# A change to a kernel

A Trainium2 kernel in raw Bass. Each change is traced through the code before it is run; then its result is given, and at the end why.

## The inputs

The reference program's inputs, by name, type and shape:

~~~text
L0_attn_X: float32 [8, 256, 256]
L0_attn_Wq: float32 [256, 256]
L0_attn_bq: float32 [256]
L0_attn_Wk: float32 [256, 256]
L0_attn_bk: float32 [256]
L0_attn_Wv: float32 [256, 256]
L0_attn_bv: float32 [256]
L0_attn_Wo: float32 [256, 256]
L0_attn_bo: float32 [256]
L0_ffn_gate_w: float32 [14, 256]
L0_ffn_cls_w: float32 [14, 256]
L0_ffn_extra_scale: float32 [14]
L0_ffn_extra_bias: float32 [14]
L0_ffn_wg: float32 [14, 176, 256]
L0_ffn_wu: float32 [14, 176, 256]
L0_ffn_wd: float32 [14, 256, 176]
L0_ffn_sg: float32 [352, 256]
L0_ffn_su: float32 [352, 256]
L0_ffn_sd: float32 [256, 352]
L0_c: float32 [8, 256]
L0_wmod: float32 [256, 1536]
~~~

## The kernel

This version passes the check below. Parts that the changes do not touch are left out, as marked.

~~~python
from contextlib import ExitStack
import concourse.bass as bass
import concourse.mybir as mybir
import numpy as np
F32, F32R, I32, U32 = mybir.dt.float32, mybir.dt.float32r, mybir.dt.int32, mybir.dt.uint32
ACT = mybir.ActivationFunctionType
ALU = mybir.AluOpType
AX = mybir.AxisListType
ds = bass.ds
P = 128
BATCH, SEQ, HID = 8, 256, 256
HEADS, HDIM = 16, 16
T = BATCH * SEQ
TILES = T // P
TPB = SEQ // P
KC = HID // P
EXPERTS, INTER, SHARED = 14, 176, 352
HALF = INTER // 2
HPAD = 96
BLOCKS = (2 * T + EXPERTS * (P - 1)) // P
SLOTS = BLOCKS * P
EARLY_SUMS = BATCH - 2
assert 4 * (EARLY_SUMS + 1) <= BLOCKS
CHUNK = 512
CT = CHUNK // P
CHUNKS = T // CHUNK
TABLE_PARTS = 4
PARTS = 3 * HDIM
STACK = PARTS + 2
ROWS_OF = 64
PAIRS = HEADS // 2
STACKS = 4
LEAD = 23
MOVED = 6 * 16
EPS = 1e-5
HEAD = 4
ROUTED = 6
SHARED_ROWS = [P, P, SHARED - 2 * P]
X_CHUNKS = ((0, 2), (2, 4), (4, 8), (8, 16))
X_CHUNK_OF = (0, 1, 2, 2, 3, 3, 3, 3)
def adaln_block(nc, x_d, bqk_d, wq_d, wk_d, wv_d, bv_d, wo_d, bo_d, route_d, escale_d, ebias_d,
                wgu_d, wd_d, sgu_d, sd_d, ct_d, wmod_d, out_d):
    mod_scr = nc.dram_tensor("mod_scr", (BATCH, 4 * HID), F32, kind="Internal").ap()
    h2_rows = nc.dram_tensor("h2_rows", (T, HID), F32, kind="Internal").ap()
    chosen = nc.dram_tensor("chosen", (1 + 2 * T + SLOTS, HID), F32, kind="Internal").ap()
    ctx = ExitStack()
    phase1, phase2 = ExitStack(), ExitStack()
    def sb(name, shape, dt=F32, where=None):
        return (where or ctx).enter_context(nc.sbuf_tensor(name, shape, dt))
    def flag(name):
        return ctx.enter_context(nc.semaphore(name))
    with ctx:
        x = sb("x", [P, TILES, HID])
        h2 = sb("h2", [P, TILES, HID])
        ident = sb("ident", [P, P])
        with nc.sbuf_tensor("at_pos", [P, 2 * TILES, P], F32R) as at_pos:
            with nc.sbuf_tensor("in_block", [P, 2 * TILES, BLOCKS + 1], F32R) as in_block:
                pass
        mod3 = sb("mod3", [P, BATCH, 3, HID])
        gates = sb("gates", [P, BATCH, HID])
        stats = sb("stats", [P, TILES, 6])
        mv = sb("mv", [P, TILES, 2])
        rstd = sb("rstd", [P, TILES])
        neghalf = sb("neghalf", [P, TILES])
        route_w = sb("route_w", [P, KC, 2 * EXPERTS])
        sd = sb("sd", [P, 3, HID])
        h2Ta = sb("h2Ta", [P, KC, T // 2])
        lg = sb("lg", [P, TILES, 2 * EXPERTS])
        escale = sb("escale", [P, EXPERTS])
        ebias = sb("ebias", [P, EXPERTS])
        def sb1(name, shape, dt=F32):
            return sb(name, shape, dt, phase1)
        stacks = [sb1(f"{side}st{i}", [P, PAIRS, SEQ], F32R) for i in range(STACKS) for side in "qk"]
        qst, kst = stacks[0::2], stacks[1::2]
        probs = sb1("probs", [P, 8, TPB, SEQ])
        vst = [sb1(f"vst{i}", [P, TPB, HEADS, 32]) for i in range(3)]
        wq, wk, wv, wo = (sb1(n, [P, KC, HID]) for n in ("wq", "wk", "wv", "wo"))
        wmod = probs[:].rearrange("p j t q -> p (j t q)")[:, 0:KC * 6 * HID].rearrange("p (k n) -> p k n", k=KC)
        ct = sb1("ct", [P, KC, BATCH])
        esc = sb1("esc", [P, KC, BATCH])
# ... lines 81 to 89 left out
        bob = sb1("bob", [P, HID])
        z1 = sb1("z1", [P, TPB, HID])
        hT = [sb1(f"hT{i}", [P, KC, SEQ]) for i in range(2)]
        qk_hi = sb1("qk_hi", [P, 4, SEQ], F32R)
        qk_lo = sb1("qk_lo", [P, 4, SEQ], F32R)
        mx = [sb1(f"mx{i}", [P, TPB, HEADS]) for i in range(2)]
        mrow = sb1("mrow", [HEADS, 2, SEQ], F32R)
        OT = sb1("OT", [P, 4, SEQ])
        rs = sb1("rs", [P, TPB, HEADS])
        On = sb1("On", [P, TPB, HID])
        OnT = sb1("OnT", [P, KC, SEQ])
        att = sb1("att", [P, TPB, HID])
        phase1.close()
        def sb2(name, shape, dt=F32):
            return sb(name, shape, dt, phase2)
        sgT = [sb2(f"sgT{i}", [P, 3, CHUNK]) for i in range(2)]
        sup = [sb2(f"sup{i}", [P, CHUNK]) for i in range(2)]
        phase3 = ExitStack()
        h2Tb = sb("h2Tb", [P, KC, T // 2], F32, phase3)
        sgu = sb("sgu", [P, KC, 2 * SHARED], F32, phase3)
        phase3.close()
        hb = [sb2(f"hb{i}", [P, HID]) for i in range(4)]
        hbT = [sb2(f"hbT{i}", [P, KC, P]) for i in range(2)]
        bsil = [sb2(f"bsil{i}", [P, INTER]) for i in range(2)]
        hg = [sb2(f"hg{i}", [P, 2, HPAD]) for i in range(2)]
        hgT = [sb2(f"hgT{i}", [HPAD, 2, P]) for i in range(2)]
        ob = [sb2(f"ob{i}", [P, HID]) for i in range(4)]
        wgu = sb2("wgu", [P, KC, EXPERTS, 2 * INTER])
        wd = sb2("wd", [HPAD, 2, EXPERTS, HID])
        zsh = sb2("zsh", [P, TILES, HID])
        r3 = [sb2(f"r{i}", [P, TILES, EXPERTS]) for i in range(7)]
        c1 = [sb2(f"c{i}", [P, TILES]) for i in range(5)]
        iotaf = sb2("iotaf", [P, EXPERTS])
        masks = sb2("masks", [P, TILES + 1, EXPERTS], F32R)
        tri = sb2("tri", [P, P], F32R)
        ones = sb2("ones", [P, P], F32R)
        before = sb2("before", [P, EXPERTS + 1, EXPERTS])
        posn = sb2("posn", [P, P])
        destn = sb2("destn", [P, 2, TILES])
        padn = sb2("padn", [P, BLOCKS])
        destf = sb2("destf", [P, BLOCKS])
        blk = sb2("blk", [P, 4, EXPERTS])
        blki = sb2("blki", [P, EXPERTS], I32)
        cend = sb2("cend", [P, EXPERTS + 1])
        bnum = sb2("bnum", [P, BLOCKS + 1])
        bcmp = sb2("bcmp", [P, BLOCKS, EXPERTS])
        ends = bcmp[:, 0:EXPERTS + 1, :]
        eidf = sb2("eidf", [P, BLOCKS])
        eid = sb2("eid", [P, BLOCKS], I32)
        slotf = sb2("slotf", [P, 2, TILES])
        sloti = sb2("sloti", [P, 2, TILES], I32)
        slot_block = sb2("slot_block", [P, 2, TILES])
        slot_pos = sb2("slot_pos", [P, 2, TILES])
        tokf = sb2("tokf", [P, BLOCKS])
        tok = sb2("tok", [P, BLOCKS], U32)
        dest = sb2("dest", [P, BLOCKS], U32)
        wsel = sb2("wsel", [P, 2, TILES])
        picked = wgu[:].rearrange("p k e n -> p (k e n)")[:, 0:TILES * 2 * HID].rearrange("p (c t d) -> p c t d", t=TILES, c=2)
        phase2.close()
        bank = [ctx.enter_context(nc.psum_tensor(f"bank{i}", [P, 512], F32)) for i in range(8)]
        ST, SM, PV = bank[0:2], bank[2:4], bank[4]
        A, B, C = bank[5], bank[6], bank[7]
        MOD_ROWS = (bank[0], bank[1], bank[4])
        GATE_UP, DOWN, COUNTS, TABLE = (bank[0:2], bank[4:6]), bank[6:8], bank[2], bank[3]
        ROWS, GU, PROD, OUT = bank[0:2], bank[2:4], bank[4:6], bank[6:8]
        def h2T(k, tokens):
            half = (h2Ta, h2Tb)[tokens.start // (T // 2)]
            return half[:, k, tokens.start % (T // 2):(tokens.stop - 1) % (T // 2) + 1]
# ... lines 158 to 163 left out
        ffn_w_in = flag("ffn_w_in")
# ... lines 165 to 180 left out
        q_hi, q_lo, k_hi, k_lo, v_done = flag("q_hi"), flag("q_lo"), flag("k_hi"), flag("k_lo"), flag("v_done")
        moved_q, moved_k = flag("moved_q"), flag("moved_k")
        psMax, max_done = flag("psMax"), flag("max_done")
        psM, m_hi, m_lo = flag("psM"), flag("m_hi"), flag("m_lo")
        mrow_in = flag("mrow_in")
        psS, exp_done = flag("psS"), flag("exp_done")
        psPV, pv_evac = flag("psPV"), flag("pv_evac")
        psOT, rs_done, on_done = flag("psOT"), flag("rs_done"), flag("on_done")
        psOnT, onT_evac = flag("psOnT"), flag("onT_evac")
        psWo, wo_evac = flag("psWo"), flag("wo_evac")
        ga_done, x1_done = flag("ga_done"), flag("x1_done")
        stat2_step, rstd2_done, z2_done, h2_step = flag("stat2_step"), flag("rstd2_done"), flag("z2_done"), flag("h2_step")
        h2_done = flag("h2_done")
        psT2, h2T_done = flag("psT2"), flag("h2T_done")
        ps_r, r_evac = flag("ps_r"), flag("r_evac")
        ps_gu, gu_evac, sg_mul = flag("ps_gu"), flag("gu_evac"), flag("sg_mul")
        ps_dn, z_evac = flag("ps_dn"), flag("z_evac")
        route_step, route_silu, route_exp = flag("route_step"), flag("route_silu"), flag("route_exp")
        masks_done, ps_cnt, slots_known, iota_step = flag("masks_done"), flag("ps_cnt"), flag("slots_known"), flag("iota_step")
        table_step = flag("table_step")
        tables_done, ps_table, rows_known, h2_out = flag("tables_done"), flag("ps_table"), flag("rows_known"), flag("h2_out")
        hb_in = [flag(f"hb_in{r}") for r in range(4)]
        ob_out = [flag(f"ob_out{r}") for r in range(4)]
        psRows, hbT_done, psGU, bsil_done = flag("psRows"), flag("hbT_done"), flag("psGU"), flag("bsil_done")
        hg_done, psProd, hgT_done, psOut, ob_done = flag("hg_done"), flag("psProd"), flag("hgT_done"), flag("psOut"), flag("ob_done")
        pads_done, wd_pads_done = flag("pads_done"), flag("wd_pads_done")
        picked_in = [flag(f"picked_in{q}") for q in range(4)]
        weighted, summed, gated = flag("weighted"), flag("summed"), flag("gated")
        sum_step, result_done, stored_out = flag("sum_step"), flag("result_done"), flag("stored_out")
        ahead = [gu_evac, hbT_done, hg_done, ob_done, psOut, psProd, hgT_done, psGU, ps_dn, z_evac]
        block = ctx.enter_context(nc.Block())
        LAST = BATCH - 1
        def after(eng, done, n):
            if n > 0:
                eng.wait_ge(done, n)
        def move_part(eng, stack, split, i, done):
            for e in range(2):
                row = ROWS_OF * e + HDIM * i
                eng.dma_start(stack[row:row + HDIM].bitcast(F32),
                              split[:, e, :].bitcast(F32)).then_inc(done, 16)
        def gate_times_up(eng, j):
            c, m = j // 3, j % 3
            rows = SHARED_ROWS[m]
            eng.wait_ge(gu_evac, HEAD + 2 * (j + 1))
            if j > 0:
                eng.wait_ge(sg_mul, j)
            eng.tensor_tensor(sgT[c % 2][0:rows, m, :], sgT[c % 2][0:rows, m, :], sup[j % 2][0:rows, :], ALU.mult
                              ).then_inc(sg_mul, 1)
        def blocks(eng, body):
            for n in range(BLOCKS):
                batch = n // 4 - 1
                body(n, n % 4, BLOCKS - 1 - n, batch if 0 <= batch < EARLY_SUMS else None)
        @block.sync
        def _(sp):
# ... lines 235 to 237 left out
            def load_x(q):
                first, last = X_CHUNKS[q]
                sp.dma_start(x[:, first:last, :], x_d[first * P:last * P, :].rearrange("(t p) d -> p t d", p=P)
                             ).then_inc(x_in[q], 16)
# ... lines 242 to 249 left out
            def move_queries(b):
                after(sp, psS, HEADS * (b - STACKS + 1))
                sp.wait_ge(q_hi, 2 * (b + 1))
                for i in (1, 2):
                    move_part(sp, qst[b % STACKS], qk_hi[:, 0:2], i, moved_q)
                sp.wait_ge(q_lo, 2 * (b + 1))
                move_part(sp, qst[b % STACKS], qk_lo[:, 0:2], 0, moved_q)
            def move_keys(b):
                after(sp, psS, HEADS * (b - STACKS + 1))
                sp.wait_ge(keys_set, min(b + 1, STACKS))
                sp.wait_ge(k_hi, 2 * (b + 1))
                for i in (0, 1):
                    move_part(sp, kst[b % STACKS], qk_hi[:, 2:4], i, moved_k)
                sp.wait_ge(k_lo, 2 * (b + 1))
                move_part(sp, kst[b % STACKS], qk_lo[:, 2:4], 2, moved_k)
            def place_maxima(b):
                for done, part in ((m_hi, 0), (m_lo, 1)):
                    sp.wait_ge(done, b + 1)
                    for e in range(2):
                        row = ROWS_OF * e + PARTS + part
                        sp.dma_start(qst[b % STACKS][row:row + 1].bitcast(F32),
                                     mrow[PAIRS * e:PAIRS * (e + 1), part, :].bitcast(F32)).then_inc(mrow_in, 16)
            def store_h2(b):
                sp.wait_ge(h2_done, b + 1)
                sp.dma_start(h2_rows[b * SEQ:(b + 1) * SEQ, :].rearrange("(t p) d -> p t d", p=P),
                             h2[:, b * TPB:(b + 1) * TPB, :]).then_inc(h2_out, 16)
            move_queries(0)
# ... lines 277 to 317 left out
            for r in range(4):
                sp.wait_ge(ob_out[r], 16 * ((BLOCKS - r + 3) // 4))
            n = TILES // 4
            for q in range(4):
# ... lines 322 to 331 left out
        def _(pe):
            def modulation_columns():
                for n in range(2 * KC):
                    for k in range(KC):
                        mm = pe.matmul(C[:, n * BATCH:(n + 1) * BATCH], wmod[:, k, n * P:(n + 1) * P], siluc[:, k, :],
                                       start=(k == 0), stop=(k == KC - 1))
                mm.then_inc(ps_cols, 1)
            def modulation_rows(n):
                for k in range(KC):
                    mm = pe.matmul(MOD_ROWS[n][0:BATCH, :], siluc[:, k, :], wmod[:, k, n * 512:n * 512 + 512],
                                   start=(k == 0), stop=(k == KC - 1))
                mm.then_inc(ps_mod, 1)
            def turn_tokens(b, out):
                pe.wait_ge(z1_done, (b + 1) * 2)
                for t in range(TPB):
                    for k in range(KC):
                        mm = pe.transpose(out[:, k * SEQ + t * P:k * SEQ + t * P + P], z1[:, t, k * P:k * P + P], ident[:])
                mm.then_inc(psT, 1)
            def project(b, w, out, c):
                for k in range(KC):
                    mm = pe.matmul(out[:, c * SEQ:(c + 1) * SEQ], w[:, k, c * P:c * P + P], hT[b % 2][:, k, :],
                                   start=(k == 0), stop=(k == KC - 1))
                return mm
            def project_q(b, c):
                if c == 0:
                    pe.wait_ge(hT_done, (b + 1) * 2)
                    after(pe, q_lo, 2 * min(b, 2))
                    if b >= 3:
                        pe.wait_ge(m_lo, b - 1)
                mm = project(b, wq, A, c)
                if c == 1:
                    mm.then_inc(psQ, 1)
            def project_k(b, c):
                if c == 0:
                    pe.wait_ge(hT_done, (b + 1) * 2)
                    after(pe, k_lo, 2 * min(b, 2))
                mm = project(b, wk, B, c)
                if c == 1:
                    mm.then_inc(psK, 1)
            def project_v(b, out, t):
                for k in range(KC):
                    mm = pe.matmul(out[:, t * HID:(t + 1) * HID], hT[b % 2][:, k, t * P:t * P + P], wv[:, k, :],
                                   start=(k == 0), stop=(k == KC - 1))
                if t == TPB - 1:
                    mm.then_inc(psV, 1)
# ... lines 377 to 388 left out
            def max_unit(m):
                max_half(m // HEADS, m % HEADS, 0)
                max_half(m // HEADS, m % HEADS, 1)
            def turn_maxima(b):
                pe.wait_ge(max_done, (b + 1) * HEADS)
                for qt in range(TPB):
                    mm = pe.transpose(A[0:HEADS, qt * P:(qt + 1) * P], mx[b % 2][:, qt, :], ident[:])
                mm.then_inc(psM, 1)
            def score_half(b, h, kt):
                e, pair = h % 2, h // 2
                if kt == 0:
                    if h == 0:
                        pe.wait_ge(mrow_in, 64 * (b + 1))
                    after(pe, exp_done, b * HEADS + h - 1)
                rows = slice(ROWS_OF * e, ROWS_OF * e + STACK)
                mm = pe.matmul(ST[e][:, kt * SEQ:(kt + 1) * SEQ], kst[b % STACKS][rows, pair, kt * P:kt * P + P],
                               qst[b % STACKS][rows, pair, :], start=True, stop=True)
                if kt == TPB - 1:
                    mm.then_inc(psS, 1)
# ... lines 408 to 419 left out
            def turn_output(b):
                pe.wait_ge(pv_evac, (b + 1) * 2)
                after(pe, wo_evac, b)
                pe.wait_ge(m_lo, min(b + 2, BATCH))
                after(pe, q_lo, 2 * min(b + 4, BATCH))
                for qt, out in enumerate((C, A)):
                    for g in range(4):
                        mm = pe.transpose(out[:, g * P:(g + 1) * P], OT[:, g, qt * P:qt * P + P], ident[:])
                    mm.then_inc(psOT, 1)
            def turn_back(b):
                pe.wait_ge(on_done, (b + 1) * 2)
                for t in range(TPB):
                    for k in range(KC):
                        mm = pe.transpose(C[:, k * SEQ + t * P:k * SEQ + t * P + P], On[:, t, k * P:k * P + P], ident[:])
                mm.then_inc(psOnT, 1)
            def project_out(b, t):
                if t == 0:
                    pe.wait_ge(onT_evac, b + 1)
                for k in range(KC):
                    mm = pe.matmul(C[:, t * HID:(t + 1) * HID], OnT[:, k, t * P:t * P + P], wo[:, k, :],
                                   start=(k == 0), stop=(k == KC - 1))
                if t == TPB - 1:
                    mm.then_inc(psWo, 1)
            def turn_second(b):
                pe.wait_ge(h2_done, b + 1)
                if b == 0:
                    pe.wait_ge(max_done, BATCH * HEADS)
                else:
                    pe.wait_ge(h2T_done, b)
                for k in range(KC):
                    for t in range(TPB):
                        mm = pe.transpose(SM[0][:, k * SEQ + t * P:k * SEQ + t * P + P], h2[:, b * TPB + t, k * P:k * P + P], ident[:])
                mm.then_inc(psT2, 1)
            def router(b):
                if b == 0:
                    pe.wait_ge(shared_w_in, 16 * 4)
                pe.wait_ge(h2T_done, b + 1)
                after(pe, r_evac, b)
                for t in range(TPB):
                    at = (b * TPB + t) * P
                    for k in range(KC):
                        mm = pe.matmul(SM[1][:, t * 2 * EXPERTS:(t + 1) * 2 * EXPERTS], h2T(k, slice(at, at + P)),
                                       route_w[:, k, :], start=(k == 0), stop=(k == KC - 1))
                mm.then_inc(ps_r, 1)
# ... lines 464 to 568 left out
            def gate_up(j, sides=(0, 1)):
# ... lines 570 to 572 left out
                if sides == (1,):
                    pass
                elif j < 2:
                    pe.wait_ge((exp_done, pv_evac)[j], BATCH * (HEADS, 2)[j])
# ... lines 577 to 586 left out
            def down(c):
                pe.wait_ge(sg_mul, 3 * (c + 1))
                if c == 0:
                    pe.wait_ge(wo_evac, BATCH)
                for half in range(2):
                    pe.wait_ge(z_evac, HEAD + 2 * (c - 1) + half + 1)
                    for t in range(2):
                        tok = (2 * half + t) * P
                        for m, rows in enumerate(SHARED_ROWS):
                            mm = pe.matmul(DOWN[half][:, t * HID:(t + 1) * HID], sgT[c % 2][0:rows, m, tok:tok + P],
                                           sd[0:rows, m, :], start=(m == 0), stop=(m == 2))
                    mm.then_inc(ps_dn, 1)
# ... lines 599 to 615 left out
            pe.wait_ge(tri_step, 3)
            pe.matmul(COUNTS[:, 0:(TILES + 1) * EXPERTS], tri[:], masks[:].rearrange("p t e -> p (t e)"), start=True, stop=False)
            for t in range(TILES):
                mm = pe.matmul(COUNTS[:, (t + 1) * EXPERTS:(TILES + 1) * EXPERTS], ones[:],
                               masks[:, t:t + 1, :].to_broadcast((P, TILES - t, EXPERTS)), start=False, stop=(t == TILES - 1))
            mm.then_inc(ps_cnt, 1)
            gate_up(7)
            gate_up(8)
            down(1)
            for j in range(9, 12):
                gate_up(j)
            for i in range(2 * TILES):
                if i % (2 * TILES // TABLE_PARTS) == 0:
                    pe.wait_ge(tables_done, 2 * (i * TABLE_PARTS // (2 * TILES) + 1))
                mm = pe.matmul(TABLE[:, 0:BLOCKS + 1], at_pos[:, i, :], in_block[:, i, :], start=(i == 0), stop=(i == 2 * TILES - 1))
            mm.then_inc(ps_table, 1)
            down(2)
            pe.wait_ge(z_evac, HEAD + 2 * (CHUNKS - 1))
            pe.wait_ge(ffn_w_in, 64)
            pe.wait_ge(pads_done, 2)
            pe.wait_ge(slots_known, 1)
            def turn_rows(n, r):
                u = r % 2
                pe.wait_ge(hb_in[r], n * 4 + 16 - 4 * r)
                pe.wait_ge(hbT_done, HEAD + n - 1)
                for k in range(KC):
                    mm = pe.transpose(ROWS[u][:, k * P:(k + 1) * P], hb[r][:, k * P:k * P + P], ident[:])
                mm.then_inc(psRows, 1)
            def expert(n):
                return pe.value_load(eid[0:1, ds(n, 1)], min_val=0, max_val=EXPERTS - 1)
            def expand(n, u, e):
                pe.wait_ge(hbT_done, HEAD + n + 1)
                pe.wait_ge(hg_done, HEAD + n - 1)
                for k in range(KC):
                    mm = pe.matmul(GU[u][:, 0:2 * INTER], hbT[u][:, k, :],
                                   wgu[:, k, ds(e, 1), :].rearrange("p o n -> p (o n)"), start=(k == 0), stop=(k == KC - 1))
                mm.then_inc(psGU, 1)
            def turn_product(n, u):
                pe.wait_ge(hg_done, HEAD + n + 1)
                pe.wait_ge(hgT_done, HEAD + n - 1)
                for s in range(2):
                    mm = pe.transpose(PROD[u][0:HPAD, s * P:(s + 1) * P], hg[u][:, s, :], ident[:])
                mm.then_inc(psProd, 1)
            def contract(n, u, e):
                pe.wait_ge(hgT_done, HEAD + n + 1)
                pe.wait_ge(ob_done, HEAD + n - 1)
                for s in range(2):
                    mm = pe.matmul(OUT[u][:, 0:HID], hgT[u][:, s, :],
                                   wd[:, s, ds(e, 1), :].rearrange("p o n -> p (o n)"), start=(s == 0), stop=(s == 1))
                mm.then_inc(psOut, 1)
            turn_rows(0, 0)
            turn_rows(1, 1)
            expand(0, 0, expert(0))
            def body(n, r, left, batch):
                u = r % 2
                if left >= 1:
                    e = expert(n + 1)
                if left >= 2:
                    turn_rows(n + 2, (r + 2) % 4)
                turn_product(n, u)
                if left >= 1:
                    expand(n + 1, 1 - u, e)
                contract(n, u, expert(n))
            blocks(pe, body)
            pe.wait_ge(ob_done, HEAD + BLOCKS)
            down(3)
        @block.scalar
        def _(act):
            act.dma_start(x[:, 0:2, :], x_d[0:2 * P, :].rearrange("(t p) d -> p t d", p=P)).then_inc(x_in[0], 16)
            act.dma_start(bqk[:], bqk_d).then_inc(bqk_in, 16)
            act.dma_start(wv[:], wv_d.rearrange("(k p) n -> p k n", p=P)).then_inc(wv_in, 16)
            act.dma_start(wo[:], wo_d.rearrange("(k p) n -> p k n", p=P)).then_inc(wo_in, 16)
            act.wait_ge(ct_in, 16)
            act.activation(esc[:], ct[:], ACT.Exp, scale=-1.0).then_inc(esc_done, 1)
            act.wait_ge(wq_in, 16)
            act.activation(wq[:], wq[:], ACT.Copy, scale=HDIM ** -0.5).then_inc(wq_scaled, 1)
            act.wait_ge(cols_done, 3)
            def modulate(b, turned):
                act.wait_ge(psT, b + 1)
                after(act, psV, b - 1)
                for k in range(KC):
                    act.activation(hT[b % 2][:, k, :], turned[:, k * SEQ:(k + 1) * SEQ], ACT.Identity,
                                   bias=sa[:, k, b:b + 1], scale=ca1[:, k, b:b + 1]).then_inc(hT_done, 1)
            def keep_q_hi(b):
                after(act, moved_q, MOVED * b)
                act.wait_ge(psQ, b + 1)
                for c in range(2):
                    act.activation(qk_hi[:, c, :], A[:, c * SEQ:(c + 1) * SEQ], ACT.Identity,
                                   bias=bqk[:, c:c + 1]).then_inc(q_hi, 1)
            def keep_k_hi(b):
                after(act, moved_k, MOVED * b)
                act.wait_ge(psK, b + 1)
                for c in range(2):
                    act.activation(qk_hi[:, 2 + c, :], B[:, c * SEQ:(c + 1) * SEQ], ACT.Identity,
                                   bias=bqk[:, 2 + c:3 + c]).then_inc(k_hi, 1)
            def keep_m_hi(b):
                after(act, mrow_in, 64 * b)
                act.wait_ge(psM, b + 1)
                act.activation(mrow[:, 0, :], A[0:HEADS, 0:SEQ], ACT.Copy, scale=-1.0).then_inc(m_hi, 1)
            def exponential(b, h):
                g, j = h // 4, h % 4
                act.wait_ge(psS, b * HEADS + (h + 1))
                if j == 0:
                    after(act, psPV, b * 4 + (g - 1))
                act.activation(probs[:, (g % 2) * 4 + j], ST[h % 2][:], ACT.Exp).then_inc(exp_done, 1)
            def keep_weighed(b, half):
                act.wait_ge(psPV, b * 4 + (2 * half + 2))
                after(act, psOT, b * 2)
                act.activation(OT[:, 2 * half:2 * half + 2, :], PV[:], ACT.Copy).then_inc(pv_evac, 1)
            def keep_turned_output(b):
                act.wait_ge(psOnT, b + 1)
                after(act, psWo, b)
                act.activation(OnT[:], C[:], ACT.Copy).then_inc(onT_evac, 1)
# ... lines 729 to 759 left out
            def keep_gate_up(j):
                c, m = j // 3, j % 3
                rows = SHARED_ROWS[m]
                act.wait_ge(ps_gu, j + 1)
                if m == 0:
                    act.wait_ge(ps_dn, HEAD + 2 * (c - 1))
                act.activation(sgT[c % 2][0:rows, m, :], GATE_UP[j % 2][0][0:rows, :], ACT.Silu).then_inc(gu_evac, 1)
                if j >= 2:
                    act.wait_ge(sg_mul, j - 1)
                act.activation(sup[j % 2][0:rows, :], GATE_UP[j % 2][1][0:rows, :], ACT.Copy).then_inc(gu_evac, 1)
            def keep_down(c):
                for half in range(2):
                    act.wait_ge(ps_dn, HEAD + c * 2 + half + 1)
                    act.activation(zsh[:, c * CT + 2 * half:c * CT + 2 * half + 2, :], DOWN[half][:], ACT.Copy).then_inc(z_evac, 1)
# ... lines 774 to 791 left out
            def keep_rows(n, u):
                act.wait_ge(psRows, n + 1)
                act.wait_ge(psGU, HEAD + n - 1)
                act.activation(hbT[u][:], ROWS[u][:, 0:HID], ACT.Copy).then_inc(hbT_done, 1)
            keep_rows(0, 0)
            keep_rows(1, 1)
            def body(n, r, left, batch):
                u = r % 2
                act.wait_ge(psGU, HEAD + n + 1)
                act.wait_ge(hg_done, HEAD + n - 1)
                act.activation(bsil[u][:], GU[u][:, 0:INTER], ACT.Silu).then_inc(bsil_done, 1)
                if left >= 2:
                    keep_rows(n + 2, u)
# ... lines 805 to 810 left out
        def _(dve):
            for i in range(2):
                dve.memset(kst[i][:].bitcast(F32), 1.0).then_inc(keys_set, 1)
            def statistics(b):
                tiles = range(b * TPB, (b + 1) * TPB)
                dve.wait_ge(x_in[X_CHUNK_OF[b]], 16)
                for t in tiles:
                    dve.bn_stats(stats[:, t, :], x[:, t, :]).then_inc(stat_step, 1)
                dve.wait_ge(stat_step, 4 * b + 2)
                for t in tiles:
                    dve.bn_aggr(mv[:, t, :], stats[:, t, :]).then_inc(stat_step, 1)
            statistics(0)
            dve.wait_ge(esc_done, 1)
            dve.wait_ge(ct_in, 16)
            dve.tensor_scalar(esc[:], esc[:], 1.0, None, ALU.add).then_inc(siluc_step, 1)
            dve.wait_ge(siluc_step, 1)
            dve.reciprocal(rec[:], esc[:]).then_inc(siluc_step, 1)
            dve.wait_ge(siluc_step, 2)
            dve.tensor_tensor(siluc[:], ct[:], rec[:], ALU.mult).then_inc(siluc_step, 1)
            def normalise(b):
                dve.wait_ge(rstd_done, b + 1)
                after(dve, psT, b)
                for t in range(TPB):
                    at = b * TPB + t
                    dve.tensor_scalar(z1[:, t, :], x[:, at, :], mv[:, at, 0:1], rstd[:, at:at + 1],
                                      ALU.subtract, ALU.mult).then_inc(z1_done, 1)
            def modulation_columns():
                dve.wait_ge(ps_cols, 1)
                dve.tensor_copy(sa[:].rearrange("p k b -> p (k b)"), C[:, 0:KC * BATCH]).then_inc(cols_done, 1)
                dve.tensor_scalar(ca1[:].rearrange("p k b -> p (k b)"), C[:, KC * BATCH:2 * KC * BATCH], 1.0, None,
                                  ALU.add).then_inc(cols_done, 1)
                dve.wait_ge(bqk_in, 16)
                dve.tensor_scalar(bqk[:, 0:2], bqk[:, 0:2], HDIM ** -0.5, None, ALU.mult).then_inc(cols_done, 1)
            def modulation_rows():
                dve.wait_ge(mod_raw, 3)
                for n, at in enumerate((2 * HID, 5 * HID)):
# ... lines 847 to 852 left out
                    dve.scalar_tensor_tensor(out=g, in0=sgn[:, n, :], scalar=-1.0, in1=g, op0=ALU.add, op1=ALU.mult
                                             ).then_inc(modr_done, 1)
                dve.tensor_scalar(modr[:, 4 * HID:5 * HID], modr[:, 4 * HID:5 * HID], 1.0, None, ALU.add).then_inc(modr_done, 1)
            def keep_q_lo(b):
                dve.wait_ge(q_hi, 2 * (b + 1))
                after(dve, moved_q, MOVED * b)
                for c in range(2):
                    dve.scalar_tensor_tensor(out=qk_lo[:, c, :], in0=A[:, c * SEQ:(c + 1) * SEQ], scalar=bqk[:, c:c + 1],
                                             in1=qk_hi[:, c, :].bitcast(F32), op0=ALU.add, op1=ALU.subtract).then_inc(q_lo, 1)
            def keep_k_lo(b):
                dve.wait_ge(k_hi, 2 * (b + 1))
                after(dve, moved_k, MOVED * b)
                for c in range(2):
                    dve.scalar_tensor_tensor(out=qk_lo[:, 2 + c, :], in0=B[:, c * SEQ:(c + 1) * SEQ], scalar=bqk[:, 2 + c:3 + c],
                                             in1=qk_hi[:, 2 + c, :].bitcast(F32), op0=ALU.add, op1=ALU.subtract).then_inc(k_lo, 1)
            def keep_v(b, out):
                dve.wait_ge(psV, b + 1)
                after(dve, psPV, 4 * (b - 2))
                dve.tensor_tensor(vst[b % 3][:, :, :, 0:HDIM], out[:].rearrange("p (t h d) -> p t h d", t=TPB, h=HEADS),
                                  bvb[:].rearrange("p (o h d) -> p o h d", o=1, h=HEADS).to_broadcast((P, TPB, HEADS, HDIM)),
                                  ALU.add).then_inc(v_done, 1)
            def max_unit(m):
                b, h = m // HEADS, m % HEADS
                e, pair = h % 2, h // 2
                if h == 0:
                    after(dve, psM, b - 1)
                dve.wait_ge(psMax, m + 1)
                at = PAIRS * e + pair
                dve.tensor_reduce(mx[b % 2][:, :, at], SM[e][:].rearrange("p (t k) -> p t k", t=TPB),
                                  AX.X, ALU.max).then_inc(max_done, 1)
            def keep_m_lo(b):
                dve.wait_ge(m_hi, b + 1)
                after(dve, mrow_in, 64 * b)
                dve.scalar_tensor_tensor(out=mrow[:, 1, :], in0=A[0:HEADS, 0:SEQ], scalar=-1.0, in1=mrow[:, 0, :].bitcast(F32),
                                         op0=ALU.mult, op1=ALU.subtract).then_inc(m_lo, 1)
            def statistics2(b):
                dve.wait_ge(x1_done, b + 1)
                first, last = b * TPB, (b + 1) * TPB
                for t in range(first, last):
                    dve.bn_stats(stats[:, t, :], x[:, t, :]).then_inc(stat2_step, 1)
                dve.wait_ge(stat2_step, first + last)
                for t in range(first, last):
                    dve.bn_aggr(mv[:, t, :], stats[:, t, :]).then_inc(stat2_step, 1)
            def normalise2(b):
                dve.wait_ge(rstd2_done, 2 * b + 2)
                for t in range(b * TPB, (b + 1) * TPB):
                    dve.tensor_scalar(h2[:, t, :], x[:, t, :], mv[:, t, 0:1], rstd[:, t:t + 1],
                                      ALU.subtract, ALU.mult).then_inc(z2_done, 1)
            def weighed_by_sum(b):
                for qt, turned in enumerate((C, A)):
                    dve.wait_ge(psOT, b * 2 + (qt + 1))
                    heads = turned[:].rearrange("p (h d) -> p h d", h=HEADS)
                    dve.reciprocal(rs[:, qt, :], heads[:, :, HDIM]).then_inc(rs_done, 1)
                    dve.wait_ge(rs_done, b * 2 + (qt + 1))
                    if qt == 0:
                        after(dve, psOnT, b)
                    dve.tensor_tensor(On[:, qt, :].rearrange("p (h d) -> p h d", h=HEADS), heads[:, :, 0:HDIM],
                                      rs[:, qt, :].rearrange("p (h o) -> p h o", o=1).to_broadcast((P, HEADS, HDIM)),
                                      ALU.mult).then_inc(on_done, 1)
            def keep_attention(b):
                dve.wait_ge(psWo, b + 1)
                after(dve, x1_done, b)
                dve.tensor_tensor(att[:], C[:].rearrange("p (t d) -> p t d", t=TPB),
                                  bob[:].rearrange("p (o d) -> p o d", o=1).to_broadcast((P, TPB, HID)), ALU.add
                                  ).then_inc(wo_evac, 1)
            def residual(b):
                dve.wait_ge(modb_in[b % 2], (b // 2 + 1) * 32)
                dve.wait_ge(wo_evac, b + 1)
                dve.tensor_tensor(att[:], att[:], mod3[:, b:b + 1, 0, :].to_broadcast((P, TPB, HID)), ALU.mult).then_inc(ga_done, 1)
                dve.wait_ge(ga_done, b + 1)
                tiles = x[:, b * TPB:(b + 1) * TPB, :]
                dve.tensor_tensor(tiles, att[:], tiles, ALU.add).then_inc(x1_done, 1)
            def modulate2(b):
                tiles = h2[:, b * TPB:(b + 1) * TPB, :]
                dve.wait_ge(z2_done, TPB * (b + 1))
                dve.wait_ge(h2_done, b)
                dve.tensor_tensor(tiles, tiles, mod3[:, b:b + 1, 2, :].to_broadcast((P, TPB, HID)), ALU.mult).then_inc(h2_step, 1)
                dve.wait_ge(h2_step, b + 1)
                dve.tensor_tensor(tiles, tiles, mod3[:, b:b + 1, 1, :].to_broadcast((P, TPB, HID)), ALU.add).then_inc(h2_done, 1)
            def keep_turned(b):
                dve.wait_ge(psT2, b + 1)
                dve.tensor_copy(h2T(slice(0, KC), slice(b * SEQ, (b + 1) * SEQ)), SM[0][:].rearrange("p (k t) -> p k t", k=KC)).then_inc(h2T_done, 1)
            def keep_logits(b):
                dve.wait_ge(ps_r, b + 1)
                dve.tensor_copy(lg[:, b * TPB:(b + 1) * TPB, :], SM[1][:, 0:TPB * 2 * EXPERTS].rearrange("p (t e) -> p t e", t=TPB)
                                ).then_inc(r_evac, 1)
# ... lines 939 to 1026 left out
            def step(ins):
                steps[0] += 1
                ins.then_inc(route_step, 1)
                dve.wait_ge(route_step, steps[0])
            def rows(v):
                return v[:].rearrange("p (t o) -> p t o", o=1).to_broadcast((P, TILES, EXPERTS))
            def cols(v):
                return v.rearrange("p (o e) -> p o e", o=1).to_broadcast((P, TILES, EXPERTS))
# ... lines 1035 to 1047 left out
            step(dve.tensor_tensor(weight, prob, cols(escale[:]), ALU.mult))
            step(dve.tensor_scalar(weight, weight, 1.0, None, ALU.add))
            dve.wait_ge(iota_step, 10)
            for onehot in (first_of, second_of):
# ... lines 1052 to 1061 left out
            dve.wait_ge(ps_cnt, 1)
            step(dve.tensor_scalar(blk[:, 0, :], COUNTS[:, TILES * EXPERTS:(TILES + 1) * EXPERTS], float(P - 1), None, ALU.add))
            step(dve.tensor_copy(blki[:], blk[:, 0, :]))
            step(dve.tensor_scalar(blki[:], blki[:], 7, None, ALU.logical_shift_right))
            step(dve.tensor_copy(blk[:, 1, :], blki[:]))
            step(dve.tensor_tensor(ends, before[:], blk[:, 1:2, :].to_broadcast((P, EXPERTS + 1, EXPERTS)), ALU.mult))
            step(dve.tensor_reduce(cend[:], ends, AX.X, ALU.add))
            step(dve.tensor_scalar(blk[:, 2, :], cend[:, 0:EXPERTS], float(P), None, ALU.mult))
            step(dve.tensor_tensor(prob, COUNTS[:, 0:TILES * EXPERTS].rearrange("p (t e) -> p t e", e=EXPERTS), cols(blk[:, 2, :]), ALU.add))
            for choice, onehot in enumerate((first_of, second_of)):
                step(dve.tensor_tensor(tie, onehot, prob, ALU.mult))
                step(dve.tensor_reduce(slotf[:, choice, :], tie, AX.X, ALU.add))
            step(dve.tensor_copy(sloti[:], slotf[:]))
            step(dve.tensor_scalar(sloti[:], sloti[:], 7, None, ALU.logical_shift_right))
            step(dve.tensor_copy(slot_block[:], sloti[:]))
            step(dve.scalar_tensor_tensor(out=slot_pos[:], in0=slot_block[:], scalar=-float(P), in1=slotf[:], op0=ALU.mult, op1=ALU.add))
            wide = 2 * TILES // TABLE_PARTS
            def of_slots(v, i, n):
                return v.rearrange("p c t -> p (c t)")[:, i:i + wide].rearrange("p (i o) -> p i o", o=1).to_broadcast((P, wide, n))
            dve.wait_ge(iota_step, 10)
            for q in range(TABLE_PARTS):
                i = q * wide
                dve.tensor_tensor(in_block[:, i:i + wide, :], bnum[:].rearrange("p (o n) -> p o n", o=1).to_broadcast(
                    (P, wide, BLOCKS + 1)), of_slots(slot_block[:], i, BLOCKS + 1), ALU.is_equal).then_inc(table_step, 1)
                dve.tensor_tensor(at_pos[:, i:i + wide, :], posn[:].rearrange("p (o n) -> p o n", o=1).to_broadcast(
                    (P, wide, P)), of_slots(slot_pos[:], i, P), ALU.is_equal).then_inc(tables_done, 1)
                dve.wait_ge(table_step, q + 1)
                dve.tensor_tensor(in_block[:, i:i + wide, :], in_block[:, i:i + wide, :].bitcast(F32),
                                  of_slots(destn[:], i, BLOCKS + 1), ALU.mult).then_inc(tables_done, 1)
            step(dve.tensor_tensor(bcmp[:], cend[:, 1:EXPERTS + 1].rearrange("p (o e) -> p o e", o=1).to_broadcast((P, BLOCKS, EXPERTS)),
                                   bnum[:, 0:BLOCKS].rearrange("p (b o) -> p b o", o=1).to_broadcast((P, BLOCKS, EXPERTS)), ALU.is_le))
            step(dve.tensor_reduce(eidf[:], bcmp[:], AX.X, ALU.add))
            step(dve.tensor_scalar(eidf[:], eidf[:], float(EXPERTS - 1), None, ALU.min))
            dve.tensor_copy(eid[:], eidf[:]).then_inc(slots_known, 1)
            for choice, onehot in enumerate((first_of, second_of)):
                step(dve.tensor_tensor(tie, onehot, weight, ALU.mult))
                step(dve.tensor_reduce(wsel[:, choice, :], tie, AX.X, ALU.add))
            dve.wait_ge(ps_table, 1)
            step(dve.tensor_scalar(tokf[:], TABLE[:, 0:BLOCKS], -1.0, 0.0, ALU.add, ALU.max))
            step(dve.tensor_copy(tok[:], tokf[:]))
            step(dve.scalar_tensor_tensor(out=destf[:], in0=TABLE[:, 0:BLOCKS], scalar=0.0, in1=padn[:], op0=ALU.is_equal, op1=ALU.mult))
            step(dve.tensor_tensor(destf[:], destf[:], TABLE[:, 0:BLOCKS], ALU.add))
            dve.tensor_copy(dest[:], destf[:]).then_inc(rows_known, 1)
            dve.tensor_scalar(tok[:], tok[:], T - 1, None, ALU.bitwise_and).then_inc(rows_known, 1)
            dve.wait_ge(ps_gu, 3 * CHUNKS)
            for u in range(2):
                dve.memset(hg[u][:], 0.0).then_inc(pads_done, 1)
            dve.wait_ge(z_evac, HEAD + 2 * (CHUNKS - 1))
            def product(n, u):
                dve.wait_ge(bsil_done, n + 1)
                dve.wait_ge(psProd, HEAD + n - 1)
                dve.tensor_tensor(hg[u][:, :, 0:HALF], bsil[u][:].rearrange("p (s n) -> p s n", s=2),
                                  GU[u][:, INTER:2 * INTER].rearrange("p (s n) -> p s n", s=2), ALU.mult
                                  ).then_inc(hg_done, 1)
            def gate_shared(b):
                z = zsh[:, ds(b * TPB, TPB), :]
                dve.tensor_tensor(z, z, gates[:, ds(b, 1), :].to_broadcast((P, TPB, HID)), ALU.mult).then_inc(sum_step, 1)
            def add_shared(b):
                tiles = x[:, ds(b * TPB, TPB), :]
                dve.wait_ge(sum_step, b * 2 + 1)
                dve.tensor_tensor(tiles, tiles, zsh[:, ds(b * TPB, TPB), :], ALU.add).then_inc(sum_step, 1)
            product(0, 0)
            def body(n, r, left, batch):
                u = r % 2
                dve.wait_ge(psProd, HEAD + n + 1)
                dve.wait_ge(psOut, HEAD + n - 1)
                dve.tensor_copy(hgT[u][:], PROD[u][0:HPAD, 0:2 * P]).then_inc(hgT_done, 1)
                if left >= 1:
                    product(n + 1, 1 - u)
                if batch is not None and r == 1:
                    gate_shared(batch)
                if batch is not None and r == 3:
                    add_shared(batch)
                dve.wait_ge(psOut, HEAD + n + 1)
                if n >= 4:
                    dve.wait_ge(ob_out[r], n * 4 - 4 * r)
                dve.tensor_copy(ob[r][:], OUT[u][:, 0:HID]).then_inc(ob_done, 1)
            blocks(dve, body)
            def add(t):
                dve.wait_ge(gated, t + 1)
                dve.tensor_tensor(x[:, t, :], x[:, t, :], picked[:, 1, t, :], ALU.add).then_inc(result_done, 1)
# ... lines 1143 to 1155 left out
        def _(pool):
            pool.memset(ident[:], 0.0).then_inc(ident_step, 1)
            pool.wait_ge(ident_step, 1)
            pool.affine_select(out=ident[:], in_=ident[:], compare_op=ALU.not_equal, fill=1.0, base=0,
                               pattern=[[-1, P]], channel_multiplier=1).then_inc(ident_done, 1)
            pool.memset(neghalf[:], -0.5).then_inc(neghalf_set, 1)
            def deviation(b):
                pool.wait_ge(stat_step, 4 * (b + 1))
                tiles = slice(b * TPB, (b + 1) * TPB)
                pool.tensor_scalar(rstd[:, tiles], mv[:, tiles, 1], EPS, None, ALU.add).then_inc(rstd_step, 1)
                pool.wait_ge(rstd_step, b + 1)
                pool.tensor_tensor(rstd[:, tiles], rstd[:, tiles], neghalf[:, tiles], ALU.pow).then_inc(rstd_done, 1)
            def normalise(b):
                pool.wait_ge(rstd_done, b + 1)
                pool.wait_ge(psT, b)
                for t in range(b * TPB, (b + 1) * TPB):
                    pool.tensor_scalar(z1[:, t % TPB, :], x[:, t, :], mv[:, t, 0:1], rstd[:, t:t + 1],
                                       ALU.subtract, ALU.mult).then_inc(z1_done, 1)
# ... lines 1174 to 1179 left out
            def residual(b):
                pool.wait_ge(modb_in[b % 2], (b // 2 + 1) * 32)
                pool.wait_ge(wo_evac, b + 1)
                pool.tensor_tensor(att[:], att[:], mod3[:, b:b + 1, 0, :].to_broadcast((P, TPB, HID)), ALU.mult
                                   ).then_inc(ga_done, 1)
                pool.wait_ge(ga_done, b + 1)
                tiles = x[:, b * TPB:(b + 1) * TPB, :]
                pool.tensor_tensor(tiles, att[:], tiles, ALU.add).then_inc(x1_done, 1)
            def deviation2(b):
                tiles = slice(b * TPB, (b + 1) * TPB)
                pool.wait_ge(stat2_step, 4 * (b + 1))
                pool.tensor_scalar(rstd[:, tiles], mv[:, tiles, 1], EPS, None, ALU.add).then_inc(rstd2_done, 1)
                pool.wait_ge(rstd2_done, 2 * b + 1)
                pool.tensor_tensor(rstd[:, tiles], rstd[:, tiles], neghalf[:, tiles], ALU.pow).then_inc(rstd2_done, 1)
            def normalise2(b):
                pool.wait_ge(rstd2_done, 2 * b + 2)
                for t in range(b * TPB, (b + 1) * TPB):
                    pool.tensor_scalar(h2[:, t, :], x[:, t, :], mv[:, t, 0:1], rstd[:, t:t + 1],
                                       ALU.subtract, ALU.mult).then_inc(z2_done, 1)
            def modulate2(b):
                tiles = h2[:, b * TPB:(b + 1) * TPB, :]
                pool.wait_ge(z2_done, TPB * (b + 1))
                pool.tensor_tensor(tiles, tiles, mod3[:, b:b + 1, 2, :].to_broadcast((P, TPB, HID)), ALU.mult
                                   ).then_inc(h2_step, 1)
                pool.wait_ge(h2_step, b + 1)
                pool.tensor_tensor(tiles, tiles, mod3[:, b:b + 1, 1, :].to_broadcast((P, TPB, HID)), ALU.add
                                   ).then_inc(h2_done, 1)
# ... lines 1207 to 1220 left out
            pool.iota(iotaf[:].bitcast(I32), pattern=[[-1, EXPERTS]], base=EXPERTS, channel_multiplier=0).then_inc(iota_step, 1)
            pool.iota(bnum[:].bitcast(I32), pattern=[[1, BLOCKS + 1]], base=0, channel_multiplier=0).then_inc(iota_step, 1)
            pool.iota(posn[:].bitcast(I32), pattern=[[1, P]], base=0, channel_multiplier=0).then_inc(iota_step, 1)
            pool.iota(destn[:].bitcast(I32), pattern=[[T, 2], [P, TILES]], base=1, channel_multiplier=1).then_inc(iota_step, 1)
            pool.memset(tri[:].bitcast(F32), 0.0).then_inc(tri_step, 1)
            pool.memset(ones[:].bitcast(F32), 1.0).then_inc(tri_step, 1)
            pool.iota(padn[:].bitcast(I32), pattern=[[P, BLOCKS]], base=1 + 2 * T, channel_multiplier=1).then_inc(iota_step, 1)
            pool.wait_ge(iota_step, 5)
            pool.wait_ge(tri_step, 2)
            for number in (iotaf, bnum, posn, destn, padn):
                pool.tensor_copy(number[:], number[:].bitcast(I32)).then_inc(iota_step, 1)
            pool.affine_select(out=tri[:], in_=tri[:].bitcast(F32), compare_op=ALU.is_ge, fill=1.0, base=0,
                               pattern=[[-1, P]], channel_multiplier=1).then_inc(tri_step, 1)
            for j in range(6):
                gate_times_up(pool, j)
            pool.wait_ge(sg_mul, 6)
            pool.memset(wd[64:HPAD], 0.0).then_inc(wd_pads_done, 1)
            pool.wait_ge(wd_pads_done, 1)
            for j in range(6, 12):
                gate_times_up(pool, j)
            pool.wait_ge(ps_gu, 3 * CHUNKS)
            pool.wait_ge(rows_known, 2)
            pool.wait_ge(h2_out, 16 * BATCH)
            def gather(n):
                pool.indirect_dma_start(hb[n % 4][:], None, h2_rows, bass.IndirectOffsetOnAxis(ap=tok[:, n:n + 1], axis=0)
                                        ).then_inc(hb_in[n % 4], 16)
            for n in range(4):
                gather(n)
            for n in range(BLOCKS):
                if n + 4 < BLOCKS:
                    pool.wait_ge(psRows, n + 1)
                    gather(n + 4)
                pool.wait_ge(ob_done, HEAD + n + 1)
                pool.indirect_dma_start(chosen, bass.IndirectOffsetOnAxis(ap=dest[:, n:n + 1], axis=0), ob[n % 4][:], None
                                        ).then_inc(ob_out[n % 4], 16)
            for t in range(TILES):
                pool.wait_ge(summed, t + 1)
                pool.tensor_tensor(picked[:, 1, t, :], picked[:, 1, t, :], gates[:, t // TPB, :], ALU.mult).then_inc(gated, 1)
def kernel(**inputs):
    import concourse.bacc as bacc
    from concourse.bass_utils import run_bass_kernel_spmd
    a = {n.replace("L0_", ""): np.asarray(v) for n, v in inputs.items()}
    arrays = host_layout(a)
    nc = bacc.Bacc("TRN2", target_bir_lowering=False, num_devices=1)
    args = [nc.dram_tensor(n, v.shape, mybir.dt.from_np(v.dtype), kind="ExternalInput").ap() for n, v in arrays.items()]
    out = nc.dram_tensor("out", (T, HID), F32, kind="ExternalOutput").ap()
    adaln_block(nc, *args, out)
    result = run_bass_kernel_spmd(nc, [arrays], core_ids=[0])
    return result.results[0]["out"].reshape(BATCH, SEQ, HID)
def host_layout(a):
    c = np.ascontiguousarray
    def by_rows(v):
        return c(v.reshape(-1, PAIRS, 2, HDIM).transpose(0, 2, 3, 1).reshape(v.shape))
    return {
# ... lines 1275 to 1279 left out
        "in_escale": a["ffn_extra_scale"], "in_ebias": a["ffn_extra_bias"],
        "in_wgu": c(np.concatenate([a["ffn_wg"], a["ffn_wu"]], axis=1).transpose(2, 0, 1)),
        "in_wd": c(a["ffn_wd"].transpose(0, 2, 1)),
        "in_sgu": c(np.concatenate([a["ffn_sg"], a["ffn_su"]]).T),
# ... lines 1284 to 1287 left out
~~~

## The check

Each version is built for the chip and then run in the instruction-level simulator with its race detector on. The run must end, and the outputs must be finite and agree with the reference within bounds. A version can fail by a data race, a semaphore race, a deadlock, NaN or inf, wrong values, a read of memory that it has not written, or a refusal by the build. The simulator fills memory that was never written with NaN and refuses most reads of bytes that still belong to an earlier tile. The race detector takes semaphore waits and drains, with what follows from them, as order. Queue order serves between TensorE's matmuls and transposes, except in the row-tile case below; on another engine it does not order a compute instruction's write after an earlier compute instruction's read, whatever the distance. It also counts as data races, when nothing orders them, two engines on one PSUM bank and 32-partition quadrant, reads included; two matmuls from different row tiles of one tiling mode into one bank and quadrant; and two Pool instructions in which different Q7 cores both read or both write the same 16 partitions, the cores being counted from each operand's start partition. A wait on an engine's compute instruction covers its earlier compute instructions. Most reads of SBUF or PSUM bytes last written under another tensor's name are refused, padding included.

## Change 1, to the kernel above

~~~diff
--- before.py
+++ after.py
@@ -32,6 +32,7 @@
 STACKS = 4
 LEAD = 23
 MOVED = 6 * 16
+GATHERS = 8
 EPS = 1e-5
 HEAD = 4
 ROUTED = 6
@@ -56,6 +57,8 @@
         with nc.sbuf_tensor("at_pos", [P, 2 * TILES, P], F32R) as at_pos:
             with nc.sbuf_tensor("in_block", [P, 2 * TILES, BLOCKS + 1], F32R) as in_block:
                 pass
+        with nc.sbuf_tensor("gathered", [P, GATHERS, HID], F32) as gathered:
+            pass
         mod3 = sb("mod3", [P, BATCH, 3, HID])
         gates = sb("gates", [P, BATCH, HID])
         stats = sb("stats", [P, TILES, 6])
@@ -108,12 +111,13 @@
         h2Tb = sb("h2Tb", [P, KC, T // 2], F32, phase3)
         sgu = sb("sgu", [P, KC, 2 * SHARED], F32, phase3)
         phase3.close()
-        hb = [sb2(f"hb{i}", [P, HID]) for i in range(4)]
+        hb = [gathered[:, i, :] for i in range(GATHERS)]
         hbT = [sb2(f"hbT{i}", [P, KC, P]) for i in range(2)]
         bsil = [sb2(f"bsil{i}", [P, INTER]) for i in range(2)]
         hg = [sb2(f"hg{i}", [P, 2, HPAD]) for i in range(2)]
         hgT = [sb2(f"hgT{i}", [HPAD, 2, P]) for i in range(2)]
         ob = [sb2(f"ob{i}", [P, HID]) for i in range(4)]
+        behind = sb2("behind", [P, 4 * HID])
         wgu = sb2("wgu", [P, KC, EXPERTS, 2 * INTER])
         wd = sb2("wd", [HPAD, 2, EXPERTS, HID])
         zsh = sb2("zsh", [P, TILES, HID])
@@ -199,7 +203,7 @@
         masks_done, ps_cnt, slots_known, iota_step = flag("masks_done"), flag("ps_cnt"), flag("slots_known"), flag("iota_step")
         table_step = flag("table_step")
         tables_done, ps_table, rows_known, h2_out = flag("tables_done"), flag("ps_table"), flag("rows_known"), flag("h2_out")
-        hb_in = [flag(f"hb_in{r}") for r in range(4)]
+        hb_in = [flag(f"hb_in{r}") for r in range(GATHERS)]
         ob_out = [flag(f"ob_out{r}") for r in range(4)]
         psRows, hbT_done, psGU, bsil_done = flag("psRows"), flag("hbT_done"), flag("psGU"), flag("bsil_done")
         hg_done, psProd, hgT_done, psOut, ob_done = flag("hg_done"), flag("psProd"), flag("hgT_done"), flag("psOut"), flag("ob_done")
@@ -634,12 +638,12 @@
             pe.wait_ge(ffn_w_in, 64)
             pe.wait_ge(pads_done, 2)
             pe.wait_ge(slots_known, 1)
-            def turn_rows(n, r):
-                u = r % 2
-                pe.wait_ge(hb_in[r], n * 4 + 16 - 4 * r)
+            def turn_rows(n):
+                u, r = n % 2, n % GATHERS
+                pe.wait_ge(hb_in[r], 16 * (n // GATHERS + 1))
                 pe.wait_ge(hbT_done, HEAD + n - 1)
                 for k in range(KC):
-                    mm = pe.transpose(ROWS[u][:, k * P:(k + 1) * P], hb[r][:, k * P:k * P + P], ident[:])
+                    mm = pe.transpose(ROWS[u][:, k * P:(k + 1) * P], hb[r][:, k * P:(k + 1) * P], ident[:])
                 mm.then_inc(psRows, 1)
             def expert(n):
                 return pe.value_load(eid[0:1, ds(n, 1)], min_val=0, max_val=EXPERTS - 1)
@@ -663,15 +667,15 @@
                     mm = pe.matmul(OUT[u][:, 0:HID], hgT[u][:, s, :],
                                    wd[:, s, ds(e, 1), :].rearrange("p o n -> p (o n)"), start=(s == 0), stop=(s == 1))
                 mm.then_inc(psOut, 1)
-            turn_rows(0, 0)
-            turn_rows(1, 1)
+            turn_rows(0)
+            turn_rows(1)
             expand(0, 0, expert(0))
             def body(n, r, left, batch):
                 u = r % 2
                 if left >= 1:
                     e = expert(n + 1)
                 if left >= 2:
-                    turn_rows(n + 2, (r + 2) % 4)
+                    turn_rows(n + 2)
                 turn_product(n, u)
                 if left >= 1:
                     expand(n + 1, 1 - u, e)
@@ -1242,14 +1246,14 @@
             pool.wait_ge(rows_known, 2)
             pool.wait_ge(h2_out, 16 * BATCH)
             def gather(n):
-                pool.indirect_dma_start(hb[n % 4][:], None, h2_rows, bass.IndirectOffsetOnAxis(ap=tok[:, n:n + 1], axis=0)
-                                        ).then_inc(hb_in[n % 4], 16)
-            for n in range(4):
+                pool.indirect_dma_start(hb[n % GATHERS], None, h2_rows, bass.IndirectOffsetOnAxis(ap=tok[:, n:n + 1], axis=0)
+                                        ).then_inc(hb_in[n % GATHERS], 16)
+            for n in range(GATHERS):
                 gather(n)
             for n in range(BLOCKS):
-                if n + 4 < BLOCKS:
+                if n + GATHERS < BLOCKS:
                     pool.wait_ge(psRows, n + 1)
-                    gather(n + 4)
+                    gather(n + GATHERS)
                 pool.wait_ge(ob_done, HEAD + n + 1)
                 pool.indirect_dma_start(chosen, bass.IndirectOffsetOnAxis(ap=dest[:, n:n + 1], axis=0), ob[n % 4][:], None
                                         ).then_inc(ob_out[n % 4], 16)
~~~

### Trace

1. The diff, hunk by hunk.
- `GATHERS = 8` is new.
- `gathered` [P, 8, 256] F32 is allocated and released where `at_pos`/`in_block` were, just before `mod3`.
- `hb` becomes eight APs `gathered[:, i, :]`; the four 1 KiB tensors go.
- `behind` [P, 1024] F32 is added after `ob`.
- `hb_in` grows from 4 to 8 semaphores.
- `turn_rows(n)` computes `u, r = n % 2, n % GATHERS` and waits for `16 * (n // GATHERS + 1)`; its three calls lose the `r` argument.
- `gather` uses `n % GATHERS`; eight gathers go first, and the loop refills at `n + GATHERS`.

2. Sizes. BLOCKS = (4096 + 1778) // 128 = 45. From the base of `mod3`, `at_pos` is 32·128·4 = 16384 B, [0, 16384); `in_block` is 32·46·4 = 5888 B, up to 22272; `mod3` is 24576 B; `gathered` is 8192 B, [0, 8192). Its scope closes before `mod3` opens, so nothing above moves and it lies wholly inside `mod3`. It shares no byte with `gates` or `in_block`. It does share bytes with the first half of `at_pos`, `i` = 0 to 15, and with `mod3` of batches 0 to 2.

3. Does a gather overwrite `at_pos` while TensorE still reads it? The TABLE matmuls end with `mm.then_inc(ps_table, 1)`. DVE runs `dve.wait_ge(ps_table, 1)`, then a chain ending in two `rows_known` increments. Pool has `pool.wait_ge(rows_known, 2)` before `gather(0)`. Both increments are needed for 2. The 32 table matmuls are therefore complete before the first gather. DVE's `at_pos` writes precede `tables_done`, for which TensorE waits (up to 8), and a wait on a DVE instruction covers its earlier ones. Write after read and write after write are both closed by `rows_known`.

4. Are the older `mod3` accesses finished? The printed readers are `residual(b)` and `modulate2(b)`, ending in `x1_done` and `h2_done`. Pool waits for `h2_out` = 16·8, and each `store_h2(b)` waits for `h2_done` b + 1. Thus `modulate2` of all eight batches is complete, and `residual` lies upstream of it through `x1_done`, `stat2_step` and `rstd2_done`. The loads into `mod3` sit behind `modb_in`, which `residual` waits for. No printed line reads `mod3` after the tables. The region has no reader left by the time of the first gather.

5. Names. TensorE reads `hb[r][:, k * P:(k + 1) * P]`, a slice of `gathered`. The gather's output `hb[n % GATHERS]` is [P, 256] of `gathered`, and all 128 partitions and 256 columns get written. Last writer and reader have one name. No printed later line reads `at_pos` or `mod3`. Dropping the index gives dims [P, 256], contiguous, the same shape as the old tensor's `[:]`. Transpose operand partitions start at 0, as before.

6. The phase 2 layout moves. Offsets from the end of `sup`:
- before: hb 0–4096, hbT 4096–6144, bsil 6144–7552, hg 7552–9088, hgT 9088–11136, ob 11136–15232.
- after: hbT 0–2048, bsil 2048–3456, hg 3456–4992, hgT 4992–7040, ob 7040–11136, behind 11136–15232.

`wgu` still starts at 15232, and everything above keeps its place, so the weight loads overlay what they did. The total use is unchanged. `behind` is neither written nor read; it only fills.

7. The shifted buffers now meet `h2Tb` (0–8192) and `sgu` (8192–13824) at other bytes. Is the earliest writer still late enough? That is `dve.memset(hg[u][:], 0.0)`, after `dve.wait_ge(ps_gu, 3 * CHUNKS)`. The new `hg` lies wholly in `h2Tb`, whose printed readers are TensorE's: the router and the gate/up matmuls. `gate_up` is partly left out, but its count of 12 is the one used here. The routers come before the table phase, because the routing chain that builds the masks uses their logits, and gate_up 7 to 11 follow COUNTS on the queue. A wait on `ps_gu` 12 therefore covers them. The old `hg` also overlapped `h2Tb` at 7552–8192.

8. The other shifted writers:
- ScalarE writes `hbT` after `act.wait_ge(psRows, n + 1)`; psRows 1 comes from a TensorE instruction queued after all gate_up matmuls.
- `bsil` is written after `psGU`, `hgT` after `psProd`, `ob` after `psOut`, each from TensorE later still.
- The DVE writes into `h2Tb` were awaited by TensorE through `h2T_done`, and the load of `sgu` through `sgu_in` = 16.

The underlying phase 1 bytes are stacks: sgT 12288 + sup 4096 = 16384, so this zone is qst[1] and kst[1] (16384–32768). Their readers are TensorE scores, with the moves before them awaited through `mrow_in` and the preceding waits. `ob` used to cover a tail beyond `sgu`; now only `behind` does. Every new overlay stands behind a TensorE increment.

9. Partial writes under the new placement. `hg` is cleared over all 96 columns, then 88 are written per side; TensorE waits for `pads_done` 2. `hgT` is written on 96 partitions and 256 columns, and read at that extent. `hbT` is written in full. No read reaches a byte of `h2Tb`.

10. Ring by hand. First trips: gathers 0 to 7 bring each `hb_in[0..7]` to 16. `turn_rows(0)` and `turn_rows(1)` wait for 16. At Pool n = 0, `psRows` ≥ 1 means `turn_rows(0)` has read slot 0; gather(8) writes slot 0 and brings `hb_in[0]` to 32. `turn_rows(8)` waits for 16·2 = 32. Middle, n = 20: slot 4, wait 48; gathers 4, 12, 20 give 48, and gather 20 was issued at Pool n = 12 after psRows 13. Last: Pool n = 36 issues gather(44), slot 4, total 16·6 = 96; `turn_rows(44)` waits for 16·(5 + 1) = 96. At n = 37 the condition 45 < 45 fails.

11. Can two gathers' increments mix on one semaphore? The Trainium skill's DMA page warns that two DMAs in flight on one semaphore can fill each other's count. Gather(n + 8) is issued only after psRows n + 1, whose transpose followed a wait for the full count of gather n. Only one gather per semaphore is ever in flight, which closes the semaphore race too.

12. Deadlock. Pool at step n waits for ob_done HEAD + n + 1, which needs block n and, through ob_out, scatter n − 4. TensorE in block n calls `turn_rows(n + 2)`, needing gather n + 2, issued at Pool step n − 6. Pool leads TensorE by more than before. `turn_rows(n + 2)` uses `u` = n % 2, agreeing with `keep_rows(n + 2, u)`, so the PSUM bank pairing stays.

13. Four more semaphores: the printed `flag` calls give about 86, and 21 lines around them are partly left out. The hardware has 256, so a growth of four is small. Twice as many gathers outstanding is at most 8 × 128 rows; the Trainium skill names a descriptor carveout of 16 KiB per partition, and at two 16 B descriptors per row this is 32 KiB over all partitions of the rings.

14. Weighing. No fault was found. The riskiest new access is the gather into `gathered` over `at_pos`/`mod3`; `pool.wait_ge(rows_known, 2)`, downstream of `ps_table`, closes it, and `h2_out` closes `mod3`. Second is the memset of the moved `hg`, closed by `ps_gu` 12. The forecast is that the version passes.

Verdict before the run: it passes the check (chance of passing: 92 in 100).

### Result

The version passed the check. It also gave the right result on a Trainium2 chip.

## Why change 1 passed

A near version failed with a data race:

~~~text
RaceCondition: Single-core race (core 0)
WRITE(wgu) without proper synchronization with prior op READ(sgu) which is PE instruction #1106, but this WRITE is only synchronized with PE instructions through #1104. The current op is SDMA packets on HWDGE queue of SP (qSPDynamicHW) engines 0,1,2,3,4,5,6,7,8,9,10,11,12,13,14,15 (#168 on engine 0).
Prior Instruction I-1944 :  PE Matmult out=[dt.float32@bank1_set:[[512, 128], [1, 512]]] in=[dt.float32@h2Ta_set+1024:[[2048, 128], [1, 512]], dt.float32@sgu_set+1056:[[1408, 128], [1, 128]]] start_tensor_calc=False stop_tensor_calc=True tile_size=(128, 128) tile_position=(0, 0)  update:S[ps_gu]++1
[cut]
~~~

From that version to this one:

~~~diff
--- before.py
+++ after.py
@@ -118,4 +118,5 @@
         hgT = [sb2(f"hgT{i}", [HPAD, 2, P]) for i in range(2)]
         ob = [sb2(f"ob{i}", [P, HID]) for i in range(4)]
+        behind = sb2("behind", [P, 4 * HID])
         wgu = sb2("wgu", [P, KC, EXPERTS, 2 * INTER])
         wd = sb2("wd", [HPAD, 2, EXPERTS, HID])
~~~

The weak place is where `wgu` starts. The placement rule comes from the code: `sb2` tensors are laid in order over bytes that `h2Tb` and `sgu` held. Counted from the end of `sup`, `h2Tb` is 0–8192 and `sgu` 8192–13824. Moving the gather buffers into `gathered` takes 4096 B out of this run, so `ob` ends at 11136. `behind` (4·256·4 = 4096 B) fills 11136–15232 and keeps `wgu` at 15232, its old start, 1408 B past `sgu`.

The near version differs only by that line. There `wgu` starts at 11136 and covers the last 2688 B of `sgu`. The message names the pair: an SP DMA write of `wgu` against PE #1106, which reads `sgu` from element 1056 (12416–12928) and updates `ps_gu`. The write is ordered only through PE #1104. The load and its waits are not printed, but those waits suffice where no byte of `sgu` is touched.

The rule, from the check and the message, is that a DMA write over bytes that TensorE reads needs a wait covering that read. The passing version avoids the need by placement.

The other new overlay, `gathered` on `at_pos` and `mod3`, is held by `pool.wait_ge(rows_known, 2)` and `pool.wait_ge(h2_out, 16 * BATCH)`.

The trace in hindsight. Step 6 decided it: "`wgu` still starts at 15232" and "it only fills". With step 7's `sgu` end of 13824, that is the margin the near version loses. Step 14 ranks the gather over `at_pos` as riskiest and leaves this margin out.

Step 13 is false in "21 lines around them are partly left out": 158 to 163 is 6 lines and 165 to 180 is 16, so 22. Its 86 flags recount correctly.

Steps 7 and 8 rest partly on left-out lines: `gate_up`, the routing chain and the `sgu` load. The simulator result settles their ordering, the sliced `hb` as a gather destination and the semaphore total for the checker. The separate chip run gave the right result with eight gathers outstanding.

To carry over. When buffers leave a sequence of overlaid SBUF tensors, recompute the start of every later tensor, DMA-loaded weights above all, against the end of the older tensors that TensorE still reads. An unused filler tensor may be what keeps them apart.
